# A change to a kernel

A Trainium2 kernel in Tile. Each change is traced through the code before it is run; then its result is given, and at the end why.

## The inputs

From the reference program:

~~~python
kernel_name = 'mk_metaformer_d4_conv_nchw128_50a030'
~~~

The reference program's inputs, by name, type and shape:

~~~text
x: float32 [4, 128, 64, 64]
L0_conv_w_reduce: float32 [32, 128]
L0_conv_b_reduce: float32 [32]
L0_conv_w_span: float32 [392, 32]
L0_conv_b_span: float32 [392]
L0_ffn_W: float32 [128, 128]
L0_ffn_V: float32 [128, 128]
L0_ffn_gamma: float32 [128]
L0_ffn_beta: float32 [128]
L1_conv_w_off: float32 [18, 128, 3, 3]
L1_conv_b_off: float32 [18]
L1_conv_w_mod: float32 [9, 128, 3, 3]
L1_conv_b_mod: float32 [9]
L1_conv_weight: float32 [128, 128, 3, 3]
L1_conv_bias: float32 [128]
L1_ffn_gate_w: float32 [64, 128]
L1_ffn_gate_b: float32 [64]
L1_ffn_weight1: float32 [64, 129, 512]
L1_ffn_weight2: float32 [64, 513, 128]
L2_conv_reweight: float32 [124, 128, 3, 3]
L2_conv_conv_w: float32 [4, 128, 3, 3]
L2_ffn_gate_w: float32 [64, 128]
L2_ffn_gate_b: float32 [64]
L2_ffn_weight1: float32 [64, 129, 512]
L2_ffn_weight2: float32 [64, 513, 128]
L3_conv_w_qkv: float32 [384, 128]
L3_conv_w_out: float32 [128, 128]
L3_conv_b_out: float32 [128]
L3_ffn_router_w: float32 [128, 8]
L3_ffn_router_b: float32 [8]
L3_ffn_expert_w: float32 [8, 128, 128]
L3_ffn_expert_b: float32 [8, 128]
~~~

## The kernel

This version passes the check below. Parts that the changes do not touch are left out, as marked.

~~~python
from contextlib import ExitStack
from functools import partial
import concourse.bass as bass
import concourse.tile as tile
from concourse import mybir
from concourse.masks import make_identity
from concourse._compat import with_exitstack
F32 = mybir.dt.float32
BF16 = mybir.dt.bfloat16
I32 = mybir.dt.int32
U32 = mybir.dt.uint32
AF = mybir.ActivationFunctionType
ALU = mybir.AluOpType
AX = mybir.AxisListType
PSUM = bass.MemoryType.PSUM
ENG = mybir.EngineType
ORDERED = {ENG.PE, ENG.Activation, ENG.DVE, ENG.Pool}
P = 128
B, H, W = 4, 64, 64
N = H * W
CH = 512
NCH = N // CH
ROWS = CH // W
NT = N // P
class Net:
    def __init__(self, tc, ins, out, const, xs):
# ... lines 27 to 29 left out
        self.ident = const.tile([P, P], F32, name="ident")
        make_identity(nc, self.ident)
        self.cent = const.tile([P, P], F32, name="cent")
        nc.vector.tensor_scalar_add(self.cent, self.ident, -1.0 / P)
        self.ewin = const.tile([P, 63], F32, name="ewin")
# ... lines 35 to 37 left out
        for e in (1e-5, 1e-6):
            t = const.tile([P, 1], F32, name=f"eps{len(self.eps)}")
            nc.vector.memset(t, e)
            self.eps[e] = t
    def row_of_ones(self, n, j):
        return self.ident[0:n, j : j + 1].to_broadcast([n, P])
    def chunk(self, b, c):
        return self.xs[:, b, c * CH : (c + 1) * CH]
    def layernorm(self, batches, eps, dst, sb, ps, banks=2, deep=1):
        self.centred(batches, eps, dst, sb, ps, banks, deep)()
    def centred(self, batches, eps, dst, sb, ps, banks=2, deep=1):
# ... lines 49 to 51 left out
        pv = ps.tile([P, CH], F32, name="ln_var", tag="pv", bufs=deep)
        squares = []
        for j, (b, c) in enumerate(todo):
            pd = ps.tile([P, CH], F32, name="ln_d", tag="pd", bufs=banks)
# ... lines 56 to 58 left out
            sq = sb.tile([P, CH], F32, name="ln_sq", tag="ln_sq", bufs=4)
# ... lines 60 to 71 left out
        rstd = sb.tile([P, CH], F32, name="ln_rstd", tag="ln_rstd", bufs=deep)
        nc.scalar.activation(rstd, pv, AF.Sqrt, bias=self.eps[eps])
        nc.vector.reciprocal(rstd, rstd)
        def scaled():
            for j, (b, c) in enumerate(todo):
                rows = slice(32 * (j % 4), 32 * (j % 4) + 32)
                own = 32 * (j % 4) + j // 4
                pb = ps.tile([P, CH], F32, name="ln_r", tag="pd", bufs=banks)
# ... lines 80 to 89 left out
    def normed(self, b, eps, dst, sb, bank):
# ... lines 91 to 93 left out
        def variances(r):
            for q in range(4):
                nc.tensor.matmul(
                    pv[32 * q : 32 * q + 32],
                    self.ewin[:, 31 - r : 63 - r],
                    squares[4 * r + q],
                    start=r == 0,
                    stop=r == 1,
                )
        for c in range(NCH):
# ... lines 104 to 107 left out
            sq = sb.tile([P, CH], F32, name="ln_sq", tag="ln_sq", bufs=6)
# ... lines 109 to 114 left out
        rstd = sb.tile([P, CH], F32, name="ln_rstd", tag="ln_rstd")
# ... lines 116 to 129 left out
def as_shape(t, like):
    return t.rearrange("p (r w) -> p r w", w=W) if len(like.shape) == 3 else t
def padded_pair(net, pool, pad, name):
    side = H + 2 * pad
    out = []
    for i in range(2):
        t = pool.tile([P, side, side], F32, name=f"{name}{i}", bufs=1)
        net.nc.gpsimd.memset(t, 0.0)
        out.append(t)
    return out
def involution(net):
    tc, nc, ins = net.tc, net.nc, net.ins
    K, DIL, PAD, CR = 7, 2, 6, 32
    SIDE = H + 2 * PAD
    TAPS, BLOCKS = 4, 4
    UNITS = 2 * K
    BAND = 16
    SEEN = BAND + 2 * PAD
    SPAN = BAND * W
    EXTRA = DIL * (TAPS - 1)
    with ExitStack() as ctx:
        dram = ctx.enter_context(tc.tile_pool(name="inv_dram", bufs=1, space=bass.MemoryType.DRAM))
        image = dram.tile([B, P, SIDE * SIDE + EXTRA], F32, name="inv_image")
        reds = dram.tile([B, P, N], F32, name="inv_reds")
        held = ctx.enter_context(tc.tile_pool(name="inv_in", bufs=2))
        wspan = held.tile([P, UNITS * BLOCKS * TAPS * 2], F32, name="wspan", bufs=1)
        bias = held.tile([P, UNITS, BLOCKS], F32, name="bspan", bufs=1)
        def load(band):
            b, r = divmod(band, H // BAND)
            seen = held.tile([P, BLOCKS, SEEN * SIDE], F32, name="inv_seen", tag="inv_seen")
            red = held.tile([P, SPAN], F32, name="inv_red", tag="inv_red")
# ... lines 161 to 170 left out
        with tc.tile_pool(name="inv_a", bufs=2) as sb, tc.tile_pool(name="inv_a_ps", bufs=2, space=PSUM) as ps:
            wred = sb.tile([P, TAPS, CR], F32, name="wred", bufs=1)
            bred = sb.tile([P, 1], F32, name="bred", bufs=1)
# ... lines 174 to 176 left out
            zero = sb.tile([P, PAD * SIDE + EXTRA], F32, name="inv_zero", bufs=1)
# ... lines 178 to 181 left out
            rows = [
                [sb.tile([P, ROWS, SIDE], F32, name=f"inv_rows{i}_{c}", bufs=1) for c in range(NCH)]
# ... lines 184 to 195 left out
            def inside(b, c):
                return rows[b % 2][c][:, :, PAD : PAD + W]
            second = net.centred([0], 1e-6, inside, sb, ps, 4, 2)
            for b in range(B):
# ... lines 200 to 202 left out
                for c in range(NCH):
# ... lines 204 to 208 left out
                    pr = ps.tile([P, CH], F32, name="inv_pr", tag="pr")
# ... lines 210 to 216 left out
                    rd = sb.tile([P, CH], F32, name="inv_rd", tag="inv_rd")
# ... lines 218 to 221 left out
        sb = ctx.enter_context(tc.tile_pool(name="inv", bufs=2))
        ps = ctx.enter_context(tc.tile_pool(name="inv_ps", bufs=1, space=PSUM))
        wtap = sb.tile([P, UNITS * BLOCKS * TAPS * 2, 16], F32, name="wtap", bufs=1)
        nc.vector.tensor_copy(wtap, wspan.unsqueeze(2).to_broadcast(list(wtap.shape)))
        wtap = wtap.rearrange("p (u n m) c -> p u n (m c)", u=UNITS, n=BLOCKS)
        fold = sb.tile([P, CR], F32, name="inv_fold", bufs=1)
# ... lines 228 to 230 left out
        def make(unit, seen, red, n):
# ... lines 232 to 234 left out
            for blk in (2 * n, 2 * n + 1):
                pk = ps.tile([P, 2, CH], F32, name="inv_pk", tag="pk", bufs=3)
# ... lines 237 to 248 left out
                prod = sb.tile([P, 2, CH], F32, name="inv_prod", tag="inv_prod", bufs=8)
# ... lines 250 to 264 left out
            return prods
        def add(unit, po, prods, h):
            m = P - CR * (unit % 2)
            for blk, prod in enumerate(prods):
                nc.tensor.matmul(
                    po[CR * blk : CR * (blk + 1), h, :],
                    fold[0:m],
                    prod[0:m, h, :],
                    start=unit == 0,
                    stop=unit == UNITS - 1,
                )
        with tc.manual_schedule(engines=ORDERED):
            before = None
            for band in range(B * H // BAND):
                b, r = divmod(band, H // BAND)
                seen, red = loaded.pop(0)
                po = ps.tile([P, 2, CH], F32, name="inv_out", tag="out")
# ... lines 282 to 296 left out
def recurrence(net):
    tc, nc, ins = net.tc, net.nc, net.ins
    with (
        tc.tile_pool(name="rnn", bufs=1) as sb,
        tc.tile_pool(name="rnn_y", bufs=3) as yp,
        tc.tile_pool(name="rnn_ps", bufs=2, space=PSUM) as ps,
    ):
        w = sb.tile([P, P], F32, name="rnn_w")
        nc.sync.dma_start(w, ins["L0_ffn_W"])
        wt = sb.tile([P, P], F32, name="rnn_wt")
        nc.sync.dma_start(wt, ins["L0_ffn_Wt"])
        vt = sb.tile([P, P], F32, name="rnn_vt")
        nc.sync.dma_start(vt, ins["L0_ffn_Vt"])
        gb = sb.tile([P, 2], F32, name="rnn_gb")
        nc.sync.dma_start(gb[:, 0:1], ins["L0_ffn_gamma"])
        nc.sync.dma_start(gb[:, 1:2], ins["L0_ffn_beta"])
        xn = sb.tile([P, B, N], F32, name="rnn_xn")
        net.layernorm(range(B), 1e-5, lambda b, c: xn[:, b, c * CH : (c + 1) * CH], sb, ps, 3)
        stats = sb.tile([P, B * NCH, nc.vector.BN_STATS_DIM], F32, name="rnn_stats")
        for j in range(B * NCH):
            b, c = divmod(j, NCH)
            pw = ps.tile([P, CH], F32, name="rnn_pw", tag="pd", bufs=3)
            nc.tensor.matmul(pw, wt, xn[:, b, c * CH : (c + 1) * CH], start=True, stop=True)
            nc.vector.bn_stats(stats[:, j, :], pw)
        mv = sb.tile([P, nc.vector.BN_AGGR_DIM], F32, name="rnn_mv")
        nc.vector.bn_aggr(mv, stats.rearrange("p j s -> p (j s)"))
        scale = sb.tile([P, 1], F32, name="rnn_scale")
# ... lines 324 to 326 left out
        shift = sb.tile([P, 1], F32, name="rnn_shift")
# ... lines 328 to 330 left out
        pt = ps.tile([P, CH], F32, name="rnn_pt", tag="pd", bufs=3)
        nc.tensor.transpose(pt[:, 0:P], w, net.ident)
        nc.vector.tensor_copy(wt, pt[:, 0:P])
        LEN, WARM, MOST, BLK = 64, 20, 1.05, 4
        SEGS = N // LEN
        PAIR = B // 2
        pt = ps.tile([P, CH], F32, name="rnn_vv", tag="pd", bufs=3)
        nc.tensor.matmul(pt[:, 0:P], vt, vt, start=True, stop=True)
        norm = sb.tile([P, 1], F32, name="rnn_norm")
        nc.vector.tensor_reduce(norm, pt[:, 0:P], AX.X, ALU.add, apply_absolute_value=True)
        pt = ps.tile([P, CH], F32, name="rnn_nt", tag="pd", bufs=3)
        nc.tensor.transpose(pt[0:1, 0:P], norm, net.ident)
        beyond = sb.tile([1, 2], F32, name="rnn_beyond")
# ... lines 344 to 347 left out
        flag = sb.tile([1, 1], I32, name="rnn_flag")
        nc.vector.tensor_copy(flag, beyond[:, 1:2])
        ends = [sb.tile([P, PAIR, SEGS + 1], F32, name=f"rnn_ends{g}") for g in range(2)]
# ... lines 351 to 353 left out
        sums = net.xs.rearrange("p b (s t) -> p t b s", t=LEN)
        def inputs(t, g):
            py = ps.tile([P, BLK, PAIR, SEGS], F32, name=f"rnn_py{g}", tag=f"py{g}", bufs=2)
            nc.tensor.matmul(
                py, wt, toks[:, t : t + BLK, g * PAIR : (g + 1) * PAIR, :], start=True, stop=True
            )
            return py
        def sweep(first, add, starts):
            last = list(starts)
            py = [inputs(first, g) for g in range(2)]
            for t0 in range(first, LEN, BLK):
                ys = [
                    yp.tile([P, BLK, PAIR, SEGS], F32, name=f"rnn_y{g}", tag=f"y{g}") for g in range(2)
# ... lines 367 to 384 left out
        def begin():
            return [e[:, :, 0:SEGS] for e in ends]
# ... lines 387 to 393 left out
def deformable(net):
    tc, nc, ins = net.tc, net.nc, net.ins
    KK, PAD = 9, 1
    SIDE = H + 2
    NO = 3 * KK
    Q4 = 4
    with ExitStack() as ctx:
        dram = ctx.enter_context(tc.tile_pool(name="dcn_dram", bufs=1, space=bass.MemoryType.DRAM))
        tables = [dram.tile([SIDE, SIDE, 4, P], F32, name=f"dcn_table{b}") for b in range(B)]
        one = ctx.enter_context(tc.tile_pool(name="dcn", bufs=1))
        sb = ctx.enter_context(tc.tile_pool(name="dcn_s", bufs=2))
        ps = ctx.enter_context(tc.tile_pool(name="dcn_ps", bufs=2, space=PSUM))
        woff = one.tile([P, KK, 32], F32, name="dcn_woff")
# ... lines 407 to 409 left out
        boff = one.tile([P, 1], F32, name="dcn_boff")
# ... lines 411 to 414 left out
        wk = one.tile([P, KK, P], F32, name="dcn_wk")
        nc.sync.dma_start(wk, ins["L1_conv_weight"])
        bias = one.tile([P, 1], F32, name="dcn_bias")
        nc.sync.dma_start(bias, ins["L1_conv_bias"])
        zero = one.tile([SIDE, P], F32, name="dcn_zero")
        nc.vector.memset(zero, 0.0)
        grids = []
        for axis in range(2):
            grid = one.tile([P, NT, KK], I32, name=f"dcn_grid{axis}")
# ... lines 424 to 430 left out
            t = one.tile([P, NT, KK], F32, name=f"dcn_at{axis}")
# ... lines 432 to 434 left out
        def new(name, dtype=F32):
            kept = 2 if name == "idx" or name[0] == "w" else 1
            return sb.tile([P, NT, KK], dtype, name=f"dcn_{name}", tag=f"dcn_{name}", bufs=kept)
        made = {}
        def plan(b):
            xp = pads[b % 2]
            tag = "pd" if b else "pt"
            def bank(tag=tag):
                return ps.tile([P, CH], F32, name=f"dcn_{tag}", tag=tag, bufs={"pt": 3, "pv": 1}.get(tag, 2))
            def inside(c):
                return xp[:, PAD + c * ROWS : PAD + (c + 1) * ROWS, PAD : PAD + W]
# ... lines 446 to 452 left out
            for c2 in range(NCH // 2):
                xt = sb.tile([W, 2 * ROWS, P], F32, name="dcn_xt", tag="dcn_xt")
# ... lines 455 to 468 left out
            off = sb.tile([P, NT, NO], F32, name="dcn_off", tag="dcn_off")
            for c4 in range(NCH // Q4):
# ... lines 471 to 484 left out
                om = sb.tile([P, CH], F32, name="dcn_om", tag="dcn_om")
# ... lines 486 to 496 left out
        def places(b, off):
# ... lines 498 to 534 left out
            made[b] = (tables[b].rearrange("y x q c -> (y x) (q c)"), idx, wq)
        def finish(b, c, po):
            xo = net.chunk(b, c)
            nc.vector.scalar_tensor_tensor(out=xo, in0=po, scalar=bias, in1=xo, op0=ALU.add, op1=ALU.add)
# ... lines 539 to 541 left out
        for b in range(B):
# ... lines 543 to 546 left out
            for c in range(NCH):
                po = ps.tile([P, CH], F32, name="dcn_out", tag="out")
                for k in range(KK):
                    pt = ps.tile([P, CH], F32, name="dcn_pt", tag="pt", bufs=3)
                    for i in range(4):
                        j = 4 * c + i
                        g = sb.tile([P, 4 * P], F32, name="dcn_g", tag="g", bufs=12)
# ... lines 554 to 559 left out
                        s = sb.tile([P, P], F32, name="dcn_part", tag="part", bufs=8)
# ... lines 561 to 573 left out
                    st = sb.tile([P, CH], F32, name="dcn_st", tag="st")
# ... lines 575 to 577 left out
def expert_choice(net, layer):
    tc, nc, ins = net.tc, net.nc, net.ins
    E, D, HID = 64, P, 512
    NH = HID // P
    EG = 4
    GROUPS = E // EG
    CG = P // EG
    PAIRS = B // 2
    EARLY, LATE = 3, 2
    GONE = -3.0e38
    w1, w2 = ins[f"L{layer}_ffn_weight1"], ins[f"L{layer}_ffn_weight2"]
    with ExitStack() as ctx:
        keep = ctx.enter_context(tc.tile_pool(name="moe", bufs=1))
        early = ctx.enter_context(tc.tile_pool(name="moe_w", bufs=EARLY))
        gate = keep.tile([D, E], F32, name="moe_gate")
        nc.sync.dma_start(gate, ins[f"L{layer}_ffn_gate_w"])
        gbias = keep.tile([P, 1], F32, name="moe_gbias")
        b2 = keep.tile([P, D], F32, name="moe_b2")
# ... lines 596 to 598 left out
        b1 = keep.tile([E, HID], F32, name="moe_b1")
        nc.sync.dma_start(b1, w1[:, D, :])
        b1t = keep.tile([P, NH, E], F32, name="moe_b1t")
        pooled = keep.tile([P, E, CG], F32, name="moe_pooled")
        nc.gpsimd.memset(pooled, 0.0)
        acts = [keep.tile([P, NH, EG, CG], F32, name=f"moe_act{i}") for i in range(2)]
        for t in acts:
            nc.gpsimd.memset(t, 0.0)
        FROM = E - EG
        back = keep.tile([P, PAIRS, FROM + P], F32, name="moe_back")
# ... lines 609 to 612 left out
        chosen = [keep.tile([P, N], F32, name=f"moe_chosen{i}") for i in range(PAIRS)]
        totals = [keep.tile([P, 1], F32, name=f"moe_total{i}") for i in range(PAIRS)]
        cgate = keep.tile([D, E], F32, name="moe_cgate")
        def load(g):
            wp = early if g % (EARLY + LATE) < EARLY else late
            e0 = g * EG
            t1 = wp.tile([D, EG, HID], F32, name="moe_w1", tag="w1")
            nc.sync.dma_start(t1, w1[e0 : e0 + EG, 0:D, :].rearrange("e d h -> d e h"))
            t2 = wp.tile([P, EG, NH * D], F32, name="moe_w2", tag="w2")
            nc.sync.dma_start(t2, w2[e0 : e0 + EG, 0:HID, :].rearrange("e (p i) o -> p e (i o)", i=NH))
            return t1, t2
        weights = [load(g) for g in range(EARLY)]
        with (
            tc.tile_pool(name="moe_a", bufs=2) as sb,
            tc.tile_pool(name="moe_a_ps", bufs=3, space=PSUM) as ps,
            tc.manual_schedule(engines=ORDERED),
        ):
            def bank(tag, name):
                return ps.tile([P, CH], F32, name=f"moe_{name}", tag=tag, bufs=3 if tag in "ab" else 1)
            stats = {}
            def stat(p, j):
                if j == 0:
                    stats[p] = (bank("pv", "pv"), [])
                pv, squares = stats[p]
                pd = bank("a", "pd")
                nc.tensor.matmul(pd, net.cent, net.chunk(2 * p + j // NCH, j % NCH), start=True, stop=True)
                sq = sb.tile([P, CH], F32, name="moe_sq", tag="moe_sq", bufs=6)
                nc.scalar.activation(sq, pd, AF.Square)
                squares.append(sq)
                if j % 4 == 1 and j > 4:
                    variances(p, j // 4 - 1)
            def variances(p, r):
                pv, squares = stats[p]
                for q in range(4):
                    nc.tensor.matmul(
                        pv[32 * q : 32 * q + 32],
                        net.ewin[:, 31 - r : 63 - r],
                        squares[4 * r + q],
                        start=r == 0,
                        stop=r == 3,
                    )
            rstds, turned = {}, {}
            def scales(p):
                variances(p, 3)
                rstd = sb.tile([P, CH], F32, name="moe_rstd", tag="moe_rstd")
                nc.scalar.activation(rstd, stats[p][0], AF.Sqrt, bias=net.eps[1e-5])
                rstds[p] = rstd
            def inverted(p):
                nc.vector.reciprocal(rstds[p], rstds[p])
            def turn_scales(p):
                pt = bank("a", "pr")
                for k in range(4):
                    nc.tensor.transpose(pt[:, k * P : (k + 1) * P], rstds[p][:, k * P : (k + 1) * P], net.ident)
                turned[p] = sb.tile([P, 2, NCH, 4], F32, name="moe_turned", tag="moe_turned")
                nc.vector.tensor_copy(
                    turned[p].rearrange("p i (a q) k -> p k q (i a)", q=4),
                    pt.rearrange("p (k q r) -> p k q r", q=4, r=32)[:, :, :, 0:4],
                )
# ... lines 671 to 692 left out
            def largest(p):
                top = sb.tile([P, 8], F32, name="moe_top", tag="moe_top")
                nc.vector.max(out=top, in_=chosen[p])
                neg = sb.tile([P, 1], F32, name="moe_neg", tag="moe_neg")
                nc.vector.tensor_scalar_mul(neg, top[:, 0:1], -1.0)
                tops[p] = (top, neg)
            def exponentials(p):
                exps[p] = sb.tile([P, N], F32, name="moe_exp", tag="moe_exp", bufs=1)
                nc.scalar.activation(exps[p], chosen[p], AF.Exp, bias=tops[p][1], accum_out=totals[p])
            def choose(p):
                lg = chosen[p]
                nc.vector.match_replace(out=lg, in_to_replace=tops[p][0], in_values=lg, imm_value=GONE)
                nc.vector.reciprocal(totals[p], totals[p])
                nc.vector.scalar_tensor_tensor(
                    out=lg, in0=lg, scalar=GONE, in1=exps[p], op0=ALU.is_equal, op1=ALU.mult
                )
                diags[p] = sb.tile([P, P], F32, name="moe_diag", tag="moe_diag")
                nc.vector.tensor_scalar_mul(diags[p], net.ident, totals[p])
            accs = {}
            def pool(p, t, on_scalar):
                if t == 0:
                    accs[p] = bank("acc", "acc")[:, 0 : 2 * E]
                pt = bank("b", "pt")[:, 0 : 3 * P].rearrange("p (n c) -> p n c", c=P)
                tok = slice(t * P, (t + 1) * P)
                for i in range(2):
                    nc.tensor.transpose(pt[:, 1 + i, :], net.xs[:, 2 * p + i, tok], net.ident)
                nc.tensor.matmul(pt[:, 0, :], chosen[p][:, tok], diags[p], start=True, stop=True)
                tt = sb.tile([P, 3, P], F32, name="moe_tt", tag="moe_tt", bufs=3)
                scale = turned[p][:, :, t // 4, t % 4]
                nc.scalar.copy(tt[:, 1:3, :], pt[:, 1:3, :])
                if on_scalar:
                    for i in range(2):
                        half = slice(i * E, (i + 1) * E)
                        nc.scalar.activation(tt[:, 0, half], pt[:, 0, half], AF.Copy, scale=scale[:, i : i + 1])
                else:
                    nc.vector.tensor_mul(
                        tt[:, 0, :].rearrange("p (i e) -> p i e", e=E),
                        pt[:, 0, :].rearrange("p (i e) -> p i e", e=E),
                        scale.unsqueeze(2).to_broadcast([P, 2, E]),
                    )
                return tt
            def gather(p, t, tt):
                for i in range(2):
                    half = slice(i * E, (i + 1) * E)
                    nc.tensor.matmul(
                        accs[p][:, half],
                        tt[:, 1 + i, :],
                        tt[:, 0, half],
                        start=t == 0 and i == 0,
                        stop=t == NT - 1 and i == 1,
                    )
            def centre(p):
                raw = sb.tile([P, 2 * E], F32, name="moe_raw", tag="moe_raw")
                nc.scalar.copy(raw, accs[p])
                pc = bank("a", "pc")[:, 0 : 2 * E]
                nc.tensor.matmul(pc, net.cent, raw, start=True, stop=True)
                nc.vector.tensor_copy(
                    pooled[:, :, 2 * p : 2 * p + 2], pc.rearrange("p (i e) -> p e i", e=E)
                )
# ... lines 752 to 757 left out
            for i in range(NH):
                nc.tensor.transpose(pg[:, i, 0:E], b1[:, i:HID:NH], net.ident[0:E, 0:E])
            nc.vector.tensor_copy(b1t, pg[:, :, 0:E])
            for j in range(2, 2 * NCH):
# ... lines 762 to 779 left out
            for n in range(PAIRS * NT):
                p, t = divmod(n, NT)
                tt = pool(p, t, p == 0 and t > 10)
                if before:
                    gather(*before)
# ... lines 785 to 798 left out
        ob = ctx.enter_context(tc.tile_pool(name="moe_out", bufs=1))
        ots = [ob.tile([P, D], F32, name=f"moe_ot{i}") for i in range(PAIRS)]
        with (
            tc.tile_pool(name="moe_b", bufs=2) as sb,
            tc.tile_pool(name="moe_b_ps", bufs=2, space=PSUM) as ps,
            tc.tile_pool(name="moe_w_b", bufs=LATE) as late,
            tc.manual_schedule(engines=ORDERED),
        ):
            def first(g):
                e0 = g * EG
                t1, t2 = weights.pop(0) if weights else load(g)
                ph = ps.tile([P, HID], F32, name="moe_ph", tag="ph")
                for j in range(EG):
                    nc.tensor.matmul(
                        ph[j * CG : (j + 1) * CG], pooled[:, e0 + j, :], t1[:, j, :], start=True, stop=True
                    )
                hs = sb.tile([P, HID], F32, name="moe_hs", tag="hs")
                nc.scalar.copy(hs, ph)
                return hs, t2
            def turn(g, hs):
                e0 = g * EG
                pt = ps.tile([P, NH, EG, CG], F32, name="moe_pt2", tag="pt2")
                for i in range(NH):
                    nc.tensor.transpose(pt[:, i].rearrange("p j k -> p (j k)"), hs[:, i:HID:NH], net.ident)
                hid = sb.tile([P, NH, EG, B], F32, name="moe_hid", tag="hid")
                nc.vector.tensor_add(
                    hid,
                    pt[:, :, :, 0:B],
                    b1t[:, :, e0 : e0 + EG].unsqueeze(3).to_broadcast([P, NH, EG, B]),
                )
                act = acts[g % 2]
                nc.scalar.activation(act[:, :, :, 0:B], hid, AF.Gelu)
                return act
            def second(g, act, t2):
                po = ps.tile([P, D], F32, name="moe_po", tag="po")
                for i in range(NH):
                    for j in range(EG):
                        nc.tensor.matmul(
                            po[j * CG : (j + 1) * CG],
                            act[:, i, j, :],
                            t2[:, j, i * D : (i + 1) * D],
# ... lines 840 to 842 left out
                out = sb.tile([P, D], F32, name="moe_outs", tag="outs", bufs=3)
                nc.vector.tensor_copy(out, po)
                return out
            handed = ps.tile([P, PAIRS, D], F32, name="moe_handed", tag="handed", bufs=1)
            def hand(g, out):
                for p in range(PAIRS):
                    nc.tensor.matmul(
                        handed[:, p, :],
                        back[:, p, FROM - EG * g : FROM - EG * g + P],
                        out,
                        start=g == 0 and p == 0,
                        stop=g == GROUPS - 1 and p == PAIRS - 1,
                    )
            hs, t2, act, outs = {}, {}, {}, {}
# ... lines 857 to 868 left out
        with tc.tile_pool(name="moe_c_ps", bufs=8, space=PSUM) as ps:
            for p in range(PAIRS):
                for c in range(NCH):
                    for i in range(2):
                        py = ps.tile([P, CH], F32, name="moe_py", tag="py")
                        part = slice(i * E, (i + 1) * E)
                        nc.tensor.matmul(
                            py, ots[p][part], chosen[p][part, c * CH : (c + 1) * CH], start=True, stop=True
                        )
                        xo = net.chunk(2 * p + i, c)
                        nc.vector.tensor_add(xo, xo, py)
def convolution(net):
    tc, nc, ins = net.tc, net.nc, net.ins
    KK, PAD, CLIPPED = 9, 1, 124
    with tc.tile_pool(name="conv", bufs=2) as sb, tc.tile_pool(name="conv_ps", bufs=2, space=PSUM) as ps:
        wk = sb.tile([P, KK, P], F32, name="conv_w", bufs=1)
        nc.sync.dma_start(wk[:, :, 0:CLIPPED], ins["L2_conv_reweight"])
        nc.sync.dma_start(wk[:, :, CLIPPED:P], ins["L2_conv_conv_w"])
        nc.vector.tensor_scalar(
            wk[:, :, 0:CLIPPED], wk[:, :, 0:CLIPPED], -1.0, 1.0, op0=ALU.max, op1=ALU.min
        )
        pads = padded_pair(net, sb, PAD, "conv_pad")
        for b in range(B):
            xp = pads[b % 2]
            def inside(_, c):
                return xp[:, PAD + c * ROWS : PAD + (c + 1) * ROWS, PAD : PAD + W]
            net.layernorm([b], 1e-6, inside, sb, ps, 4)
            whole = xp[:, PAD : PAD + H, PAD : PAD + W]
            nc.vector.tensor_scalar(whole, whole, -1.0, 1.0, op0=ALU.max, op1=ALU.min)
            for c in range(NCH):
                po = ps.tile([P, CH], F32, name="conv_po", tag="po")
                for k in range(KK):
                    i, j = divmod(k, 3)
                    seen = xp[:, c * ROWS + i : c * ROWS + i + ROWS, j : j + W]
                    nc.tensor.matmul(as_shape(po, seen), wk[:, k, :], seen, start=k == 0, stop=k == KK - 1)
                xo = net.chunk(b, c)
                nc.vector.tensor_add(xo, xo, po)
def attention(net):
    tc, nc, ins = net.tc, net.nc, net.ins
    HEADS, DH = 4, 32
    SCALE = DH ** (-0.5)
    QT = CH // P
    NG = B * NCH
    LEAD = 6
    with ExitStack() as ctx:
        dram = ctx.enter_context(tc.tile_pool(name="att_dram", bufs=1, space=bass.MemoryType.DRAM))
        waiting = [dram.tile([P, N], F32, name=f"att_waiting{b}") for b in range(B)]
        one = ctx.enter_context(tc.tile_pool(name="att", bufs=1))
        wo = one.tile([P, P], F32, name="att_wo")
        nc.sync.dma_start(wo, ins["L3_conv_w_out"])
        bo = one.tile([P, 1], F32, name="att_bo")
        nc.sync.dma_start(bo, ins["L3_conv_b_out"])
        ones_b = one.tile([P, P], BF16, name="att_ones_b")
        nc.vector.memset(ones_b, 1.0)
        ones_f = one.tile([P, DH], F32, name="att_ones_f")
        nc.vector.memset(ones_f, 1.0)
        ident_b = one.tile([P, P], BF16, name="att_ident_b")
        nc.vector.tensor_copy(ident_b, net.ident)
        parts = one.tile([P, QT, P], BF16, name="att_parts")
        nc.vector.memset(parts, 0.0)
        cw = one.tile([P, 3 * P], F32, name="att_cw")
        with tc.tile_pool(name="att_w", bufs=1) as wp, tc.tile_pool(name="att_w_ps", bufs=1, space=PSUM) as ps:
            wqkv = wp.tile([P, 3 * P], F32, name="att_wqkv")
            nc.sync.dma_start(wqkv, ins["L3_conv_w_qkv"])
            pw = ps.tile([P, CH], F32, name="att_pw")
            nc.tensor.matmul(pw[:, 0 : 3 * P], net.cent, wqkv, start=True, stop=True)
            nc.vector.tensor_copy(cw, pw[:, 0 : 3 * P])
        sb = ctx.enter_context(tc.tile_pool(name="att_s", bufs=2))
        ps = ctx.enter_context(tc.tile_pool(name="att_ps", bufs=1, space=PSUM))
        def bank(tag, dtype=F32):
            return ps.tile([P, CH], dtype, name=f"att_{tag}", tag=tag, bufs={"sc": 3}.get(tag, 1))
        def banks():
            return ps.tile([P, 2, CH], F32, name="att_mx", tag="mx", bufs=2)
        def new_query():
            return sb.tile([P, CH], F32, name="att_q", tag="att_q", bufs=3)
        def pair():
            return sb.tile([P, 2, CH], F32, name="att_pair", tag="att_pair", bufs=1)
        state = {}
        def project(b):
            ks = sb.tile([P, N], F32, name="att_k", tag="att_k")
            scale = sb.tile([P, CH], F32, name="att_scale", tag="att_scale", bufs=1)
            turned = sb.tile([P, NCH, QT], F32, name="att_turned", tag="att_turned")
            qs = {}
            state[b] = (ks, qs, turned)
            for c in range(0, NCH, 2):
                pd = banks()
                for i in range(2):
                    nc.tensor.matmul(pd[:, i, :], net.cent, net.chunk(b, c + i), start=True, stop=True)
                sq = pair()
                nc.scalar.activation(sq, pd, AF.Square)
                yield
                pv = banks()[:, 0, :]
                r = c // 4
                for i in range(2):
# ... lines 963 to 965 left out
                    )
                rows = slice(32 * (c % 4), 32 * (c % 4) + 64)
                if r == 0:
                    nc.vector.tensor_copy(scale[rows], pv[rows])
                else:
                    nc.vector.tensor_add(scale[rows], scale[rows], pv[rows])
                yield
            nc.scalar.activation(scale, scale, AF.Sqrt, bias=net.eps[1e-6])
            for i in range(QT):
                part = scale[:, i * P : (i + 1) * P]
                nc.vector.reciprocal(part, part)
                yield
            for c in range(0, NCH, 2):
                pb = banks()
                for i in range(2):
                    rows = slice(32 * ((c + i) % 4), 32 * ((c + i) % 4) + 32)
                    own = rows.start + c // 4
                    nc.tensor.matmul(
                        pb[:, i, :],
                        net.ident[rows, own : own + 1].to_broadcast([32, P]),
                        scale[rows],
                        start=True,
                        stop=True,
                    )
                for i in range(2):
                    pk = bank("sc")
                    nc.tensor.matmul(pk, cw[:, P : 2 * P], net.chunk(b, c + i), start=True, stop=True)
                    k = ks[:, (c + i) * CH : (c + i + 1) * CH]
                    nc.scalar.copy(k, pk)
                    nc.vector.tensor_mul(k, k, pb[:, i, :])
                q = None if b == 0 and c == 0 else pair()
                for i in range(2):
                    pq = bank("sc")
                    nc.tensor.matmul(pq, cw[:, 0:P], net.chunk(b, c + i), start=True, stop=True)
                    if q is None:
                        qs[c + i] = new_query()
                    into = qs[c + i] if q is None else q[:, i, :]
                    nc.scalar.activation(into, pq, AF.Copy, scale=SCALE)
                    nc.vector.tensor_mul(into, into, pb[:, i, :])
                if q is not None:
                    nc.sync.dma_start(waiting[b][:, c * CH : (c + 2) * CH].rearrange("p (i t) -> p i t", i=2), q)
                yield
            pt = banks()[:, 0, :]
            for k in range(QT):
                nc.tensor.transpose(pt[:, k * P : (k + 1) * P], scale[:, k * P : (k + 1) * P], net.ident)
            nc.vector.tensor_copy(
                turned.rearrange("p (r q) k -> p k q r", q=4),
# ... lines 1013 to 1015 left out
        def query(b, c):
            q = new_query()
            nc.sync.dma_start(q, waiting[b][:, c * CH : (c + 1) * CH])
            state[b][1][c] = q
        vals = {}
        def values(b, c):
            if c == 0:
                vals[b] = one.tile([P, NT, P], F32, name="att_vals", tag="att_vals")
            pv = bank("sc").rearrange("p (t c) -> p t c", c=P)
            for t in range(QT):
                tok = slice((QT * c + t) * P, (QT * c + t + 1) * P)
                nc.tensor.matmul(pv[:, t, :], net.xs[:, b, tok], cw[:, 2 * P : 3 * P], start=True, stop=True)
            nc.vector.tensor_mul(
                vals[b][:, QT * c : QT * (c + 1), :],
                pv,
                state[b][2][:, c, :].unsqueeze(2).to_broadcast([P, QT, P]),
            )
        lows = {}
        def pass_a(g):
            b, c = divmod(g, NCH)
            ks, qs, _ = state[b]
            q = qs[c]
            low = sb.tile([P, QT, HEADS], F32, name="att_low", tag="att_low")
            for t in range(QT):
                most = sb.tile([P, HEADS, NCH], F32, name="att_most", tag="att_most")
                for kc in range(NCH):
                    for half in range(2):
                        pm = banks()
                        for i in range(2):
                            h = 2 * half + i
                            r = slice(h * DH, (h + 1) * DH)
                            nc.tensor.matmul(
                                pm[:, i, :],
                                q[r, t * P : (t + 1) * P],
                                ks[r, kc * CH : (kc + 1) * CH],
                                start=True,
                                stop=True,
                            )
                        nc.vector.tensor_reduce(most[:, 2 * half : 2 * half + 2, kc], pm, AX.X, ALU.max)
                        if kc == NCH - 1 and half == 1:
                            nc.vector.tensor_reduce(low[:, t, :], most, AX.X, ALU.max, negate=True)
                            if t == QT - 1:
                                finish_a(low, pm[:, 0, 0 : QT * HEADS])
                        yield
        def finish_a(low, left):
            part = parts.rearrange("p t (h j) -> p t h j", h=HEADS)
            left = left.rearrange("p (t h) -> p t h", h=HEADS)
            nc.vector.tensor_copy(left, low)
            for j in range(3):
                nc.vector.tensor_copy(part[:, :, :, j], left)
                if j < 2:
                    nc.vector.tensor_sub(left, left, part[:, :, :, j])
        def bring(g):
            pt = bank("sc", BF16)
            for t in range(QT):
                nc.tensor.transpose(pt[:, t * P : (t + 1) * P], parts[:, t, :], ident_b)
            rows = sb.tile([P, CH], BF16, name="att_rows", tag="att_rows")
            nc.vector.tensor_copy(rows, pt)
            lows[g] = rows
        def lowered(g, h):
            r = slice(h * DH, (h + 1) * DH)
            pe = bank("sc")
            nc.tensor.matmul(pe, ones_b[r], lows[g][r], start=True, stop=False)
            return pe
        def product(block, b, t, ex, half):
            if t == 0 and half == 0:
                block["pv"] = bank("pv")
            cols = slice(half * CH // 2, (half + 1) * CH // 2)
            for h in range(HEADS):
                r = slice(h * DH, (h + 1) * DH)
                nc.tensor.matmul(
                    block["pv"][r, cols],
                    vals[b][:, t, r],
                    ex[:, h, cols],
                    start=t == 0 and half == 0,
                    stop=t == NT - 1 and half == 1,
                )
        def add_up(block, t, ex):
            name = "sum" if t % 3 == 1 else "acc"
            if t < 2:
                block[name] = sb.tile([P, HEADS, CH], F32, name=f"att_{name}", tag=f"att_{name}", bufs=2)
                if t == 1:
                    nc.sync.dma_start(block["sum"], ex)
                else:
                    nc.gpsimd.tensor_copy(block["acc"], ex)
            elif t % 3 == 1:
                nc.gpsimd.dma_start(block["sum"], ex, accum_op=ALU.add)
            else:
                nc.gpsimd.tensor_add(block["acc"], block["acc"], ex)
        def join(block):
            nc.gpsimd.dma_start(block["sum"], block["acc"], accum_op=ALU.add)
        def take(block):
            block["hidden"] = sb.tile([P, CH], F32, name="att_hidden", tag="att_hidden", bufs=1)
            nc.scalar.copy(block["hidden"], block["pv"])
        def total(block):
            po = bank("sc")
            for h in range(HEADS):
                nc.tensor.matmul(
                    po[h * DH : (h + 1) * DH], ones_f, block["sum"][:, h, :], start=True, stop=True
                )
            block["inv"] = sb.tile([P, CH], F32, name="att_inv", tag="att_inv", bufs=1)
            nc.vector.tensor_copy(block["inv"], po)
        def invert(block, i):
            part = block["inv"][:, i * P : (i + 1) * P]
            nc.vector.reciprocal(part, part)
        def scale(block):
            nc.gpsimd.tensor_mul(block["hidden"], block["hidden"], block["inv"])
        def project_out(block, g):
            po = bank("sc")
            nc.tensor.matmul(po, wo, block["hidden"], start=True, stop=True)
            xo = net.chunk(*divmod(g, NCH))
            nc.vector.scalar_tensor_tensor(out=xo, in0=po, scalar=bo, in1=xo, op0=ALU.add, op1=ALU.add)
        with tc.manual_schedule(engines=ORDERED):
            for _ in project(0):
# ... lines 1130 to 1140 left out
            def at(slot, do, *args):
                queue.setdefault(slot, []).append(partial(do, *args))
            first = lowered(0, 2)
            before = None
            for g in range(NG):
                b, c = divmod(g, NCH)
                ks, qs, _ = state[b]
                if c == 6 and b + 1 < B:
                    side = project(b + 1)
                block = {}
                for t in range(NT):
                    slot = g * NT + t
                    ex = sb.tile([P, HEADS, CH], F32, name="att_ex", tag="att_ex", bufs=5)
                    for half in range(2):
                        next(a, None)
                        heads = (2, 3) if half == 0 else (0, 1)
                        scores = (first, lowered(g, heads[1]))
                        for h, pe in zip(heads, scores):
                            r = slice(h * DH, (h + 1) * DH)
                            nc.tensor.matmul(pe, ks[r, t * P : (t + 1) * P], qs[c][r], start=False, stop=True)
                            nc.scalar.activation(ex[:, h, :], pe, AF.Exp)
                        if half == 0:
                            first = lowered(g, 0)
                        elif slot + 1 < NG * NT:
                            first = lowered(g + (t == NT - 1), 2)
                        if before:
                            product(*before, half)
                    if before:
                        of, _, ot, oe = before
# ... lines 1170 to 1172 left out
                    for do in queue.pop(slot, ()):
                        do()
                    if c == 0 and b and t % 4 == 0:
                        values(b, t // 4)
                    if t == 20 and g + 2 < NG:
                        query(*divmod(g + 2, NCH))
                    if t == NT - LEAD - 1:
# ... lines 1180 to 1182 left out
                        if ahead < NG:
# ... lines 1184 to 1186 left out
                            a = pass_a(ahead)
                    if t == NT - 3 and g + 1 < NG:
                        bring(g + 1)
                    next(side, None)
# ... lines 1191 to 1196 left out
                at(slot + 16, project_out, block, g)
            for half in range(2):
                product(*before, half)
            take(block)
            add_up(block, t, ex)
# ... lines 1202 to 1204 left out
def top2_experts(net):
    tc, nc, ins = net.tc, net.nc, net.ins
    E, Q4 = 8, 4
    QUADS = B * NCH // Q4
    with ExitStack() as ctx:
        one = ctx.enter_context(tc.tile_pool(name="top2", bufs=1))
        sb = ctx.enter_context(tc.tile_pool(name="top2_s", bufs=2))
        ps = ctx.enter_context(tc.tile_pool(name="top2_ps", bufs=2, space=PSUM))
        wr = one.tile([P, 32], F32, name="top2_wr")
        nc.sync.dma_start(wr, ins["L3_ffn_router_w"])
        br = one.tile([P, 1, E], F32, name="top2_br")
        nc.sync.dma_start(br[:, 0, :], ins["L3_ffn_router_b"].to_broadcast([P, E]))
        be = one.tile([P, Q4, P], F32, name="top2_be")
        nc.sync.dma_start(be, ins["L3_ffn_expert_b"].rearrange("r (q c) -> r q c", c=P))
        we = one.tile([P, E, P], F32, name="top2_we")
        nc.sync.dma_start(we, ins["L3_ffn_expert_w"].rearrange("e d c -> d e c"))
        number = one.tile([P, 16, E], I32, name="top2_number")
        nc.gpsimd.iota(number, pattern=[[0, 16], [1, E]], base=-E, channel_multiplier=0)
        rank = one.tile([P, 16, E], F32, name="top2_rank")
        nc.vector.tensor_scalar_mul(rank, number, -1.0)
        gates = []
        for i in range(2):
            t = one.tile([P, Q4, P], F32, name=f"top2_gates{i}")
            nc.vector.memset(t, 0.0)
            gates.append(t)
        def bank(tag):
            return ps.tile([P, CH], F32, name=f"top2_{tag}", tag=tag, bufs={"pw": 4}.get(tag, 2))
        def small(name, last=1):
            shape = [P, 16, last] if last > 1 else [P, 16]
            return sb.tile(shape, F32, name=f"top2_{name}", tag=f"top2_{name}")
        def of_token(t):
            return t.unsqueeze(2).to_broadcast([P, 16, E])
        def first_best(lg, name):
            most = small(f"most{name}")
            nc.vector.tensor_reduce(most, lg, AX.X, ALU.max)
            hit = small(f"hit{name}", E)
            nc.vector.tensor_tensor(hit, lg, of_token(most), ALU.is_equal)
            nc.vector.tensor_mul(hit, hit, rank)
            place = small(f"place{name}")
            nc.vector.tensor_reduce(place, hit, AX.X, ALU.max)
            nc.vector.tensor_tensor(hit, rank, of_token(place), ALU.is_equal)
            return most, hit
        def choose(pt, g):
            v = pt.rearrange("p (k q c) -> p k q c", k=Q4, q=Q4)
            rstd = sb.tile([P, Q4, Q4], F32, name="top2_rstd", tag="top2_rstd")
# ... lines 1250 to 1252 left out
            lg4 = lg.rearrange("p (k q) e -> p k q e", q=Q4)
            nc.vector.tensor_mul(lg4, v[:, :, :, 0:E], rstd.unsqueeze(3).to_broadcast([P, Q4, Q4, E]))
            nc.vector.tensor_add(lg, lg, br.to_broadcast([P, 16, E]))
            most0, hit0 = first_best(lg, 0)
            rest = small("rest", E)
            nc.vector.scalar_tensor_tensor(
                out=rest, in0=hit0, scalar=-3e38, in1=lg, op0=ALU.mult, op1=ALU.add
            )
            most1, hit1 = first_best(rest, 1)
# ... lines 1262 to 1272 left out
            for i in range(2):
                nc.vector.tensor_mul(
                    dst[:, 0, i], src[:, i], rstd.unsqueeze(3).to_broadcast([P, Q4, Q4, 4])
                )
                nc.vector.tensor_copy(dst[:, 1, i], src[:, i])
        made = {}
        def prepare(quad):
            b, r = divmod(quad, NCH // Q4)
            d = sb.tile([P, Q4, CH], F32, name="top2_d", tag="top2_d")
            squares = []
            for q in range(Q4):
# ... lines 1284 to 1286 left out
                sq = sb.tile([P, CH], F32, name="top2_sq", tag="top2_sq", bufs=4)
                nc.scalar.activation(sq, pd, AF.Square)
                squares.append(sq)
                if q % 2:
                    yield
            pl = bank("pd")
            rows = [slice(32 * q, 32 * q + 32) for q in range(Q4)]
            for q in range(Q4):
                nc.tensor.matmul(pl[rows[q]], wr, d[:, q, :], start=True, stop=False)
            for q in range(Q4):
                nc.tensor.matmul(pl[rows[q]], net.ewin[:, 31 - E : 63 - E], squares[q], start=False, stop=True)
            lt = sb.tile([P, CH], F32, name="top2_lt", tag="top2_lt")
            nc.scalar.copy(lt, pl)
            yield
            pt = bank("pd")
            for k in range(Q4):
                tok = slice(k * P, (k + 1) * P)
                nc.tensor.transpose(pt[:, tok], lt[:, tok], net.ident)
            g = gates[quad % 2]
            choose(pt, g)
# ... lines 1307 to 1309 left out
            for k in range(Q4):
                nc.tensor.transpose(pg[:, k * P : (k + 1) * P], g[:, k, :], net.ident)
            gt = sb.tile([P, CH], F32, name="top2_gt", tag="top2_gt")
            nc.scalar.copy(gt, pg)
            made[quad] = (d, gt)
            yield
        def gated(quad, q, i):
            d, gt = made[quad]
            out = []
            for j in range(4):
                rows = slice(32 * j, 32 * j + 32)
                own = 32 * j + 2 * q + i
                pw = bank("pw")
                nc.tensor.matmul(
                    pw, net.ident[rows, own : own + 1].to_broadcast([32, P]), gt[rows], start=True, stop=True
                )
                out.append(pw)
            for j in range(4):
                xg = sb.tile([P, CH], F32, name="top2_xg", tag="top2_xg", bufs=9)
# ... lines 1329 to 1332 left out
        with tc.manual_schedule(engines=ORDERED):
# ... lines 1334 to 1337 left out
            for n, (quad, q, i) in enumerate(halves):
                if q == 0 and i == 0 and quad + 1 < QUADS:
                    side = prepare(quad + 1)
                now, ready = ready, gated(*halves[n + 1]) if n + 1 < len(halves) else None
                if i == 0:
                    po = bank("po")
                    nc.tensor.matmul(po, be[:, q, :], made[quad][1], start=True, stop=False)
                for j in range(4):
                    nc.tensor.matmul(po, we[:, 4 * i + j, :], now[j], start=False, stop=i == 1 and j == 3)
                next(side, None)
                if i == 1:
                    b, c = divmod(quad * Q4 + q, NCH)
                    xo = net.chunk(b, c)
                    nc.vector.tensor_add(xo, xo, po)
                    nc.sync.dma_start(net.out[b, :, c * CH : (c + 1) * CH], xo)
PHASES = (
# ... lines 1354 to 1363 left out
def metaformer(ctx, tc, ins, out):
    nc = tc.nc
    const = ctx.enter_context(tc.tile_pool(name="const", bufs=1))
    xs = const.tile([P, B, N], F32, name="xs")
    for b in range(B):
        nc.sync.dma_start(xs[:, b, :], ins["x"][b])
    net = Net(tc, ins, out, const, xs)
    for phase in PHASES:
        phase(net)
# ... lines 1373 to 1375 left out
    def column(v):
        return v.reshape(-1, 1)
    def taps(v):
        return v.reshape(v.shape[0], v.shape[1], 9).transpose(1, 2, 0)
# ... lines 1380 to 1409 left out
def kernel(**inputs):
# ... lines 1411 to 1414 left out
    for name, v in laid_out(inputs).items():
        arrays[f"in_{name}"] = v
        ins[name] = nc.dram_tensor(
            f"in_{name}", v.shape, mybir.dt.from_np(v.dtype), kind="ExternalInput"
        ).ap()
    out = nc.dram_tensor("out", (B, P, N), F32, kind="ExternalOutput").ap()
# ... lines 1421 to 1425 left out
~~~

## The check

Each version is built for the chip and then run in the instruction-level simulator with its race detector on. The run must end, and the outputs must be finite and agree with the reference within bounds. A version can fail by a data race, a semaphore race, a deadlock, NaN or inf, wrong values, a read of memory that it has not written, or a refusal by the build. The simulator fills memory that was never written with NaN and refuses most reads of bytes that still belong to an earlier tile. Tile gives a tile its slot at its first write; tiles of one tag take their slots in the order in which the code first writes them, while other ready work may be reordered; a deadlock over slots is found when the kernel is built.

## Change 1, to the kernel above

~~~diff
--- before.py
+++ after.py
@@ -1040,18 +1040,23 @@
                 most = sb.tile([P, HEADS, NCH], F32, name="att_most", tag="att_most")
                 for kc in range(NCH):
                     for half in range(2):
-                        pm = banks()
+                        alone = g == 0 and half == 0
+                        pm = [bank("sc") for i in range(2)] if alone else banks()
                         for i in range(2):
                             h = 2 * half + i
                             r = slice(h * DH, (h + 1) * DH)
                             nc.tensor.matmul(
-                                pm[:, i, :],
+                                pm[i] if alone else pm[:, i, :],
                                 q[r, t * P : (t + 1) * P],
                                 ks[r, kc * CH : (kc + 1) * CH],
                                 start=True,
                                 stop=True,
                             )
-                        nc.vector.tensor_reduce(most[:, 2 * half : 2 * half + 2, kc], pm, AX.X, ALU.max)
+                        if alone:
+                            for h in range(2):
+                                nc.vector.tensor_reduce(most[:, h, kc : kc + 1], pm[h], AX.X, ALU.max)
+                        else:
+                            nc.vector.tensor_reduce(most[:, 2 * half : 2 * half + 2, kc], pm, AX.X, ALU.max)
                         if kc == NCH - 1 and half == 1:
                             nc.vector.tensor_reduce(low[:, t, :], most, AX.X, ALU.max, negate=True)
                             if t == QT - 1:
@@ -1073,10 +1078,13 @@
             nc.vector.tensor_copy(rows, pt)
             lows[g] = rows
         def lowered(g, h):
+            pe = bank("sc")
+            lower(pe, g, h, 0)
+            return pe
+        def lower(pe, g, h, half):
             r = slice(h * DH, (h + 1) * DH)
-            pe = bank("sc")
-            nc.tensor.matmul(pe, ones_b[r], lows[g][r], start=True, stop=False)
-            return pe
+            cols = slice(half * CH // 2, (half + 1) * CH // 2)
+            nc.tensor.matmul(pe[:, cols], ones_b[r], lows[g][r, cols], start=half == 0, stop=False)
         def product(block, b, t, ex, half):
             if t == 0 and half == 0:
                 block["pv"] = bank("pv")
@@ -1122,7 +1130,9 @@
             nc.gpsimd.tensor_mul(block["hidden"], block["hidden"], block["inv"])
         def project_out(block, g):
             po = bank("sc")
-            nc.tensor.matmul(po, wo, block["hidden"], start=True, stop=True)
+            for h in range(HEADS):
+                r = slice(h * DH, (h + 1) * DH)
+                nc.tensor.matmul(po[r], wo[:, r], block["hidden"], start=True, stop=True)
             xo = net.chunk(*divmod(g, NCH))
             nc.vector.scalar_tensor_tensor(out=xo, in0=po, scalar=bo, in1=xo, op0=ALU.add, op1=ALU.add)
         with tc.manual_schedule(engines=ORDERED):
@@ -1157,6 +1167,7 @@
                         scores = (first, lowered(g, heads[1]))
                         for h, pe in zip(heads, scores):
                             r = slice(h * DH, (h + 1) * DH)
+                            lower(pe, g, h, 1)
                             nc.tensor.matmul(pe, ks[r, t * P : (t + 1) * P], qs[c][r], start=False, stop=True)
                             nc.scalar.activation(ex[:, h, :], pe, AF.Exp)
                         if half == 0:
~~~

### Trace

1. The hunks, in order.
- Hunk 1, `pass_a`: for `g == 0 and half == 0`, `pm` becomes two tiles of tag `sc` (bufs 3, one bank each) instead of one `mx` tile of two banks. Two reduces write `most[:, h, kc : kc + 1]`.
- Hunk 2, `lowered`: split into `lower(pe, g, h, half)`. Each call writes 256 of the 512 columns of `pe`, with `start=half == 0`. `lowered` issues half 0 only.
- Hunk 3, `project_out`: one matmul into `po` becomes four, `po[r]` from `wo[:, r]`, 32 partitions each.
- Hunk 4, main loop: `lower(pe, g, h, 1)` is placed just before the score matmul into `pe`.

2. Hunk 1, shapes and writers. With `half == 0`, `h = i`, so head 0 goes to `pm[0]` and head 1 to `pm[1]`. Each matmul is lhsT `q[r, 128 cols]` [32,128], rhs `ks[r, 512 cols]` [32,512], out [128,512] fp32, which is one bank. The reduce reads `pm[h]` [128,512] along X into `most[:, h, kc : kc + 1]` [128,1], a VectorE read of PSUM into SBUF. For kc = 0 to 7 it writes `most[:, 0:2, kc]`, and half 1 writes `most[:, 2:4, kc]`. All 4 × 8 entries are therefore written before the reduce into `low[:, t, :]`. `finish_a(low, pm[:, 0, ...])` runs under `half == 1`, where `alone` is false and `pm` is the three-dimensional `mx` tile. The list is never indexed that way.

3. Hunk 1, do two row tiles meet in one bank? Head 0 uses rows 0 to 31 and head 1 rows 32 to 63. They write two tiles that are live together, so they sit in two banks. On slot reuse with three slots, kc = 0 takes slots a and b, and kc = 1 takes c and a. The tile in slot a is first written only after release of the earlier tile, which follows that tile's reduce. A VectorE read therefore stands between the two PE writes to that bank.

4. Hunk 1, slots of `sc`. Each trip holds two `sc` tiles, both written and read before the `yield`, so nothing is held across a yield. The lines that drive `pass_a(0)` (1130 to 1140) are left out. The printed lines fix its place: `first = lowered(0, 2)` reads `lows[0]`, which `bring` makes from `parts`, which `finish_a` writes in the last trip of `pass_a(0)`. So `pass_a(0)` ends before `first` holds a slot, and two of three slots suffice. No tag is added. The printed tags give mx 2 × 2 + sc 3 + pv 1 = 8 banks, as before.

5. Hunks 2 and 4, written-bits. The Trainium skill, PSUM — Partial Sum Buffer, states that a first matmul clears the bits over the whole bank for the quadrants it writes. It also states that a later matmul without that flag overwrites where the bit is clear and adds where it is set. For one `pe`:
- Half 0, `start=True`, out [128, 0:256]: clears all four quadrants of the bank and sets columns 0 to 255.
- Half 1, `start=False`, columns 256 to 511: the bits are clear, so it overwrites and sets them.
- Score matmul, `start=False`, all 512 columns: adds everywhere.
The sum is the old one, and all 512 columns are written before `Exp` reads `pe`.

6. Can another start clear this bank between half 0 and half 1? Only a matmul into the same bank could, and the bank belongs to `pe` until its `Exp`. `product` writes `pv`, `pass_a` writes `mx`, and `values`, `bring`, `total`, `project_out` and `project` take another `sc` slot. The cleared bits survive the gap.

7. Does half 1 use the same `g` and `h` as half 0?
- g = 0, t = 0, half 0: `first = lowered(0, 2)` pairs with h = 2, and `lowered(0, 3)` with h = 3.
- Same slot, half 1: `first = lowered(g, 0)` pairs with h = 0, and `lowered(0, 1)` with h = 1.
- g = 5, t = 31, half 1: `first = lowered(6, 2)`. It is completed at g = 6, t = 0 by `lower(pe, 6, 2, 1)`, which reads `lows[6]`, the same tile.
- g = 31, t = 31: `slot + 1 < NG * NT` is 1024 < 1024, false, so no tile is left half made.
`lows[g]` is written whole by `tensor_copy(rows, pt)`. Its last read stays at t = 31 of its own g, where `lowered(g, 1)` already read it, so tag `att_rows` (bufs 2) sees no longer lifetime. Operands are bf16 `ones_b[r]` [32,128] and `lows[g][r, cols]` [32,256], both starting on partition 32h, with the column offset at 512 bytes.

8. Neighbours on PE. All three matmuls into one `pe` use the same `r`, so they belong to one row tile. The Trainium skill, TensorE: Matmul & The Clock Gate, states that matmuls start and finish in program order, so half 1 lands before the score is added. The neighbours with another `r` write another `pe`. The new matmul precedes `Exp` on its bank in the code, so ScalarE waits for it through the score matmul. Each `pe` still gets its first write inside `lowered`, so the `sc` allocation order in the main loop is unchanged: `first`, the second score, then the next `first` as third tile.

9. Hunk 3. Out is `wo.T @ hidden`, so output partition m comes from column m of `wo`. `po[r]` with `wo[:, r]` [128,32] gives partitions 32h to 32h+31, starting at 0, 32, 64 and 96, each matching its column tile. Each start clears its own quadrant only, and each matmul is a whole group over K = 128. The Trainium skill, PSUM — Partial Sum Buffer, quotes that different column tiles may use one bank together and different row tiles may not. All four use rows 0 to 127, so they differ in column tile alone. The four cover 128 partitions × 512 columns before `scalar_tensor_tensor` reads `po`, which remains its only PSUM tensor input. The removed matmul carried the wait on `scale`'s write of `hidden`, and each new matmul reads `hidden` and is again ordered after that write.

10. Weighing. No fault follows from the printed lines: slots, shapes, indices and sums all close. The riskiest new access is `lower(pe, g, h, 1)`, a write without start onto columns 256 to 511 that still hold an earlier tile's data. It is closed by `start=half == 0` in `lower`, issued through `lowered` on the same bank, which clears those bits so that the write overwrites. Next comes the pair of `sc` tiles in `pass_a(0)`, closed by step 4. The version is expected to pass.

Verdict before the run: it passes the check (chance of passing: 80 in 100).

### Result

The version passed the check.

## Why change 1 passed

A near version failed with a data race:

~~~text
PsumBankConflict: PSUM bank conflict (core 0): PE WRITE(att_sc_27870) and the earlier PE WRITE(att_sc_27870) both use PSUM bank 5, partitions 0-31, and nothing orders them: the earlier instruction is PE instruction #8608 and engine PE is only synchronized with PE instructions through #8602. PSUM collision: two Tensor Engine matmuls from different row tiles (stationary operands at SBUF partitions 64 and 96, tiling mode 32x128) write the same PSUM bank quadrant (partitions 0-127 and 0-127) without ordering. The PE array runs different row tiles of one tiling mode concurrently; on trn2 this is NRT error 1004 (PSUM_COLLISION) at 4 or more fp32 columns per matmul and silently wrong sums at 1-2 co [cut]
~~~

From that version to this one (the hunks that bear on the fault; 3 others are left out):

~~~diff
--- before.py
+++ after.py
@@ -1088,9 +1080,10 @@
         def lowered(g, h):
             pe = bank("sc")
-            for i in range(2 if h % 2 == 0 else 1):
-                r = slice((h + i) * DH, (h + i + 1) * DH)
-                cols = slice(i * CH // 2, CH // 2 * (i + 1)) if h % 2 == 0 else slice(0, CH)
-                nc.tensor.matmul(pe[:, cols], ones_b[i][r], lows[g][r, cols], start=i == 0, stop=False)
+            lower(pe, g, h, 0)
             return pe
+        def lower(pe, g, h, half):
+            r = slice(h * DH, (h + 1) * DH)
+            cols = slice(half * CH // 2, (half + 1) * CH // 2)
+            nc.tensor.matmul(pe[:, cols], ones_b[r], lows[g][r, cols], start=half == 0, stop=False)
         def product(block, b, t, ex, half):
             if t == 0 and half == 0:
@@ -1175,4 +1168,5 @@
                         for h, pe in zip(heads, scores):
                             r = slice(h * DH, (h + 1) * DH)
+                            lower(pe, g, h, 1)
                             nc.tensor.matmul(pe, ks[r, t * P : (t + 1) * P], qs[c][r], start=False, stop=True)
                             nc.scalar.activation(ex[:, h, :], pe, AF.Exp)
~~~

The riskiest place is the split of the seeding matmul into two column halves of one `sc` bank. Two rules decide it.

The Trainium skill, PSUM — Partial Sum Buffer, says a first matmul clears the written-bits of the whole bank for the quadrants it writes, here all four. `start=half == 0` therefore leaves columns 256 to 511 clear, and `lower(pe, g, h, 1)` overwrites them before the score adds.

The same page says different row tiles may not use one bank together, and the message agrees. In `lower`, `r = slice(h * DH, (h + 1) * DH)` ignores `half`, so both halves and the score matmul share one row tile.

The near version used `r = slice((h + i) * DH, (h + i + 1) * DH)`. For h = 2 that gives rows 64 to 95, then 96 to 127, back to back into one `pe` at disjoint columns. This matches "stationary operands at SBUF partitions 64 and 96" on `att_sc_27870`, bank 5. The pair is likely `first = lowered(0, 2)`; the message names no source line. The page reports this collision on trn2 as error 1004; neither version was run on a chip.

The trace in hindsight. Step 8 decided it: all three matmuls into one `pe` "use the same `r`", the exact property the near version broke. Step 5 closed the written-bits risk.

Step 4 placed `pass_a(0)` by inference around left-out driving lines, and its 4 + 3 + 1 = 8 banks counts printed tags only. Step 6 relied on the left-out lines starting no matmul in a held `pe`. The pass settles these for the build and simulator: no slot deadlock on `sc`, and the write without start onto columns 256 to 511 gave right values.

To carry over. When a matmul into one PSUM bank is split or a matmul is added there, check that neighbouring writes to the same bank and quadrant in one tiling mode, with nothing ordering them, start their stationary operands on the same partition, since disjoint columns do not separate row tiles. Check also that, where writes to one bank and quadrant add onto one another, only the first carries `start`.
